# A change to a kernel

A Trainium2 kernel in raw Bass. Each change is traced through the code before it is run; then its result is given, and at the end why.

## The inputs

From the reference program:

~~~python
kernel_name = 'mk_adaln_attn_ffn_d1_seqx_r4_1d57a6'
~~~

The reference program's inputs, by name, type and shape:

~~~text
x: float32 [32, 64, 1024]
cond_128: float32 [32, 128]
fside_S_0: float32 [64]
L0_cond_W0: float32 [128, 128]
L0_cond_b0: float32 [128]
L0_cond_W1: float32 [128, 128]
L0_cond_b1: float32 [128]
L0_cond_W2: float32 [128, 8]
L0_cond_b2: float32 [8]
L0_cond_weight: float32 [8, 64, 64, 1]
L0_cond_bias_k: float32 [8, 64]
L0_attn_Wqkv: float32 [1024, 1088]
L0_attn_Wo: float32 [1024, 1024]
L0_cond2_weight: float32 [64, 16, 9]
L0_cond2_c_weight: float32 [64, 128]
L0_ffn_weight: float32 [1024, 1024]
L0_ffn_lora_A: float32 [8, 1024, 16]
L0_ffn_lora_B: float32 [8, 16, 1024]
L0_ffn_gw1: float32 [32, 1024]
L0_ffn_gb1: float32 [32]
L0_ffn_ln_gamma: float32 [32]
L0_ffn_ln_beta: float32 [32]
L0_ffn_gw2: float32 [8, 32]
L0_ffn_gb2: float32 [8]
~~~

## The kernel

This version passes the check below. Parts that the changes do not touch are left out, as marked.

~~~python
from contextlib import ExitStack
import numpy as np
import concourse.bass as bass
from concourse import mybir
F32 = mybir.dt.float32
F32R = mybir.dt.float32r
ALU = mybir.AluOpType
ACT = mybir.ActivationFunctionType
AX = mybir.AxisListType
P = 128
BS, CH, L = 32, 64, 1024
PAIRS = BS // 2
KC = L // P
NH, HD = 32, 32
QKV = NH * HD + 2 * HD
EX = 8
R = 16
GH = 4 * EX
LG = EX * R + GH
TAPS, PH = 9, 4
LP = L // PH
N_TOK = BS * CH
CAPACITY = int(3.0 * N_TOK / EX)
HALF = 1024
NEG = -1e30
N_COND = 10
COND_ATT = 4
COND_ROWS = 8
COND_AGG = 5
GATE_VAR = 7
GATE_GAP = 24
GATE_STEPS = 29
def wait_past(eng, semaphore, value):
    if not isinstance(value, int) or value > 0:
        eng.wait_ge(semaphore, value)
def build(nc, xt, xp, emb_t, c_w0, c_b0, c_w1, c_b1, c_w2, c_b2, c_w, c_bk, wq, wkv, wo, tab, ident_d,
          conv_w, cw_t, fside, ffn_w, lg_w, lora_b, gate_c, out):
    agg_d = nc.dram_tensor("agg_d", (BS, CH, CH), F32, kind="Internal").ap()
    aggb_d = nc.dram_tensor("aggb_d", (PAIRS, P), F32, kind="Internal").ap()
    ctxb_d = nc.dram_tensor("ctxb_d", (PAIRS, P), F32, kind="Internal").ap()
    x1_d = nc.dram_tensor("x1_d", (PAIRS, P, L), F32, kind="Internal").ap()
    ctx = ExitStack()
    with ctx:
        def sb(name, shape, dt=F32, stack=ctx):
            return stack.enter_context(nc.sbuf_tensor(name, shape, dt))
        def sem(name):
            return ctx.enter_context(nc.semaphore(name))
        w_hi = sb("w_hi", [P, KC, L], F32R)
        w_lo = sb("w_lo", [P, KC, L], F32R)
        stage = sb("stage", [P, 2, L])
        ident = sb("ident", [P, P])
        wc = sb("wc", [P, 2, 3, P])
        a_mem = ExitStack()
        early = ExitStack()
        cw_sb = sb("cw_sb", [EX, CH * CH], F32, early)
        agg_sb = sb("agg_sb", [BS, CH * CH], F32, early)
        early.close()
        wo_hi = sb("wo_hi", [P, KC, L], F32R, a_mem)
        wo_lo = sb("wo_lo", [P, KC, L], F32R, a_mem)
        x_hi = sb("x_hi", [P, KC, P], F32R, a_mem)
        x_lo = sb("x_lo", [P, KC, P], F32R, a_mem)
        tab_sb = sb("tab_sb", [P, NH, CH], F32, a_mem)
        sc = sb("sc", [P, NH, CH], F32, a_mem)
        pt = sb("pt", [P, NH // 2, P], F32, a_mem)
        qt = sb("qt", [P, KC, P], F32, a_mem)
        xt_sb = sb("xt_sb", [P, KC, P], F32, a_mem)
        y = sb("y", [P, L], F32, a_mem)
        wkv_sb = sb("wkv_sb", [P, KC, 2 * HD], F32, a_mem)
        bdk = sb("bdk", [P, 2, 4, CH], F32, a_mem)
        bdagg = sb("bdagg", [P, 2, 2, CH], F32, a_mem)
        bdv = sb("bdv", [P, 2, 2 * HD], F32, a_mem)
        aggb = sb("aggb", [P, P], F32, a_mem)
        yk4 = sb("yk4", [P, 4, HD], F32, a_mem)
        yv = sb("yv", [P, HD], F32, a_mem)
        ones = sb("ones", [P, P], F32, a_mem)
        cs_q = sb("cs_q", [P, KC + 1], F32, a_mem)
# ... lines 77 to 92 left out
        early = ExitStack()
        wsum = sb("wsum", [P, QKV], F32, early)
        wsumk4 = sb("wsumk4", [P, 4, HD], F32, early)
        emb_sb = sb("emb_sb", [P, BS], F32, early)
        cwt_sb = sb("cwt_sb", [P, CH], F32, early)
        w0_sb = sb("w0_sb", [P, P], F32, early)
        w1_sb = sb("w1_sb", [P, P], F32, early)
        early.close()
        at_hi = sb("at_hi", [P, KC, P], F32R, a_mem)
        at_lo = sb("at_lo", [P, KC, P], F32R, a_mem)
        xres = sb("xres", [P, L], F32, a_mem)
        a_mem.close()
        acc = sb("acc", [P, PAIRS, L])
        x4 = sb("x4", [P, 4, LP + 2])
        ctxb = sb("ctxb", [P, P])
        cv = sb("cv", [P, 2, KC, P])
        cv_hi = sb("cv_hi", [P, 2, KC, P], F32R)
        cv_lo = sb("cv_lo", [P, 2, KC, P], F32R)
        lgw = sb("lgw", [P, KC, LG])
        x1r = sb("x1r", [P, L])
        tmp_a = sb("tmp_a", [P, PAIRS, EX * R])
        gc = sb("gc", [P, 3 * GH + EX * GH + 2 * EX])
        g_in = sb("g_in", [P, GH])
# ... lines 116 to 129 left out
        tmpw = sb("tmpw", [P, 2, EX * R])
        tt_sb = sb("tt_sb", [P, 2, P])
        rows3 = "p a b -> p (a b)"
        places = [stage[:, 0, :], stage[:, 1, :], sc[:, 0:16, :].rearrange(rows3), sc[:, 16:32, :].rearrange(rows3),
                  pt[:, 0:8, :].rearrange(rows3), pt[:, 8:16, :].rearrange(rows3), xres[:],
                  xt_sb[:].rearrange(rows3), y[:]]
        PLACE = [0, 1, 2, 3, 4, 5, 0, 1] + [6, 0, 1, 6, 0, 1, 6, 0] + [1, 0, 7, 8, 1, 0, 7, 8]
        def before_in_place(n):
            return max((m for m in range(n) if PLACE[m] == PLACE[n]), default=None)
        def landed(eng, n):
            eng.wait_ge(ld_stage[PLACE[n]], 16 * (PLACE[:n + 1].count(PLACE[n])))
        slot = [ctx.enter_context(nc.psum_tensor(f"slot{i}", [P, HALF], F32)) for i in range(3)]
        bank6 = ctx.enter_context(nc.psum_tensor("bank6", [P, 512], F32))
        bank7 = ctx.enter_context(nc.psum_tensor("bank7", [P, 512], F32))
        ld_cond, ld_const, ld_late = sem("ld_cond"), sem("ld_const"), sem("ld_late")
        ld_wkv = sem("ld_wkv")
# ... lines 146 to 149 left out
        agg_act, agg_dve = sem("agg_act"), sem("agg_dve")
        w_hi_done, w_lo_done, w_sum_done = sem("w_hi_done"), sem("w_lo_done"), sem("w_sum_done")
        wsum_kv, cs_psum, cs_ready = sem("wsum_kv"), sem("cs_psum"), sem("cs_ready")
        x_hi_ready, x_lo_ready, y_psum, y_ready = sem("x_hi_ready"), sem("x_lo_ready"), sem("y_psum"), sem("y_ready")
        qt_psum, qt_ready, vv_psum = sem("qt_psum"), sem("qt_ready"), sem("vv_psum")
        aggb_picked, bdv_ready = sem("aggb_picked"), sem("bdv_ready")
        score_psum, score_ready, max_ready = sem("score_psum"), sem("score_ready"), sem("max_ready")
        shifted, exp_ready, sum_ready = sem("shifted"), sem("exp_ready"), sem("sum_ready")
        rsum_ready, prob_ready, pt_psum, pt_ready = sem("rsum_ready"), sem("prob_ready"), sem("pt_psum"), sem("pt_ready")
        at_psum, at_hi_ready, at_lo_ready = sem("at_psum"), sem("at_hi_ready"), sem("at_lo_ready")
        wo_psum, x1_ready = sem("wo_psum"), sem("x1_ready")
        ld_b, ld_x4, ld_ctx, ld_x1r, st_out = sem("ld_b"), sem("ld_x4"), sem("ld_ctx"), sem("ld_x1r"), sem("st_out")
        pads_zero, conv_psum, cv_ready = sem("pads_zero"), sem("conv_psum"), sem("cv_ready")
        cv_hi_ready, cv_lo_ready, lg_psum, lg_ready = sem("cv_hi_ready"), sem("cv_lo_ready"), sem("lg_psum"), sem("lg_ready")
        main_psum, acc_ready = sem("main_psum"), sem("acc_ready")
# ... lines 165 to 167 left out
        LAST = PAIRS - 1
        flat = "p a b -> p (a b)"
        block = ctx.enter_context(nc.Block())
        @block.sync
        def _(sp):
            sp.dma_start(xt_sb[:], xt[0]).then_inc(ld_xt, 16)
            conds = ((emb_sb[:], emb_t), (w0_sb[:], c_w0), (b01_sb[:, 0:1], c_b0), (w1_sb[:], c_w1),
                     (b01_sb[:, 1:2], c_b1), (w2_sb[:], c_w2), (b2_sb[:], c_b2), (bk_sb[:], c_bk),
                     (cwt_sb[:], cw_t), (fs_sb[:], fside))
            assert len(conds) == N_COND
            for t, s in conds:
                sp.dma_start(t, s).then_inc(ld_cond, 16)
            sp.dma_start(ident[:], ident_d).then_inc(ld_const, 16)
            sp.dma_start(cw_sb[:], c_w).then_inc(ld_const, 16)
            def stage_in(n, src):
                m = before_in_place(n)
                if m is not None:
                    sp.wait_ge(w_hi_done, m + 1)
                    sp.wait_ge(w_lo_done, m + 1)
                    if m < KC:
                        sp.wait_ge(w_sum_done, m + 1)
                sp.dma_start(places[PLACE[n]], src).then_inc(ld_stage[PLACE[n]], 16)
            for c in range(KC):
                stage_in(c, wq[c])
            sp.dma_start(wkv_sb[:], wkv).then_inc(ld_wkv, 16)
            sp.wait_ge(agg_act, 2)
            sp.wait_ge(agg_dve, 2)
            sp.dma_start(agg_d.rearrange("b i o -> b (i o)"), agg_sb[:]).then_inc(st_rows, 16)
# ... lines 196 to 200 left out
            def load_agg(n):
                for b in range(2):
                    for r in range(2):
                        sp.dma_start(bdagg[CH * b:CH * b + CH, b, r, :], agg_d[2 * n + b]).then_inc(ld_agg, 16)
                sp.dma_start(aggb[:], aggb_d[n].partition_broadcast(P)).then_inc(ld_aggb, 16)
            load_agg(0)
            for c in range(3):
                stage_in(KC + c, wo[c])
            sp.dma_start(tab_sb[:], tab).then_inc(ld_late, 16)
            sp.dma_start(wc[:], conv_w).then_inc(ld_late, 16)
            def next_x(n):
                sp.wait_ge(y_psum, n)
                sp.dma_start(xt_sb[:], xt[n]).then_inc(ld_xt, 16)
            def next_agg(n):
                sp.wait_ge(vv_psum, n)
                sp.wait_ge(qt_ready, n)
                load_agg(n)
            def residual(n):
                wait_past(sp, st_x1, 16 * n)
                sp.dma_start(xres[:], xp[n]).then_inc(ld_xres, 16)
            def store_x1(n):
                sp.wait_ge(x1_ready, n + 1)
                sp.dma_start(x1_d[n], xres[:]).then_inc(st_x1, 16)
# ... lines 224 to 230 left out
            def a_loads(i):
                next_agg(i + 1)
                residual(i - 1)
                next_x(i + 2)
                store_x1(i - 1)
# ... lines 236 to 238 left out
            next_agg(LAST)
            residual(LAST - 2)
            for c in range(4):
                if c == 2:
                    sp.wait_ge(y_psum, PAIRS)
                if c == 3:
                    sp.wait_ge(qt_psum, PAIRS)
                stage_in(2 * KC + c, ffn_w[c])
            store_x1(LAST - 2)
            residual(LAST - 1)
            def load_x4(n):
                for ph in range(PH):
                    sp.dma_start(x4[32 * ph:32 * ph + 32, :, 1:LP + 1],
                                 x1_d[n][:, LP * ph:LP * ph + LP].rearrange("(g c) l -> c g l", g=4)
                                 ).then_inc(ld_x4, 16)
            def load_ctx(n):
                sp.dma_start(ctxb[:], ctxb_d[n].partition_broadcast(P)).then_inc(ld_ctx, 16)
            sp.wait_ge(pads_zero, 1)
            load_x4(0)
            load_ctx(0)
            for c in range(4, KC):
                stage_in(2 * KC + c, ffn_w[c])
            store_x1(LAST - 1)
            residual(LAST)
            sp.wait_ge(conv_psum, 1)
            sp.dma_start(lgw[:], lg_w).then_inc(ld_b, 16)
            sp.dma_start(gc[:], gate_c).then_inc(ld_b, 16)
            sp.dma_start(x1r[:], x1_d[0]).then_inc(ld_x1r, 16)
            sp.wait_ge(st_x1, 32)
            load_x4(1)
            sp.wait_ge(cv_ready, 1)
            load_ctx(1)
            store_x1(LAST)
            sp.wait_ge(st_x1, 16 * PAIRS)
            sp.dma_start(lb_sb[:], lora_b).then_inc(ld_b, 16)
            def b_next(n):
                sp.wait_ge(conv_psum, n)
                load_x4(n)
                sp.wait_ge(cv_ready, n)
                load_ctx(n)
            def b_residual(n):
                sp.wait_ge(acc_ready, n)
                sp.dma_start(x1r[:], x1_d[n]).then_inc(ld_x1r, 16)
            with sp.Fori(1, LAST) as i:
                b_next(i + 1)
                b_residual(i)
            b_residual(LAST)
            with sp.Fori(0, PAIRS) as i:
                sp.wait_ge(out_ready, i + 1)
                sp.dma_start(out[i], acc[:, bass.ds(i, 1), :].rearrange("p a n -> p (a n)")).then_inc(st_out, 16)
            sp.wait_ge(st_out, 16 * PAIRS)
        @block.tensor
        def _(pe):
            def split_product(dst, a_hi, a_lo, b_hi, b_lo, before=lambda c: None):
                for c in range(KC):
                    before(c)
                    for t, (a, b) in enumerate(((a_hi, b_hi), (a_hi, b_lo), (a_lo, b_hi))):
                        for k in range(2):
                            m = pe.matmul(dst[:, 512 * k:512 * k + 512], a(c), b[:, c, 512 * k:512 * k + 512],
                                          start=(c == 0 and t == 0), stop=(c == KC - 1 and t == 2))
                return m
            pe.wait_ge(ld_cond, 16 * N_COND)
            pe.matmul(bank7[:, 0:BS], w0_sb[:], emb_sb[:], start=True, stop=True).then_inc(cond_pe, 1)
            pe.wait_ge(cond_act, 1)
            pe.matmul(bank7[:, BS:2 * BS], w1_sb[:], h_sb[:, 0, :], start=True, stop=True).then_inc(cond_pe, 1)
# ... lines 304 to 322 left out
            def products(n, before=lambda c: None):
                pe.wait_ge(x_hi_ready, n + 1)
                pe.wait_ge(x_lo_ready, n + 1)
                split_product(slot[2], lambda c: x_hi[:, c, :], lambda c: x_lo[:, c, :], w_hi, w_lo, before)
                for c in range(KC):
                    m = pe.matmul(bank6[:, 0:2 * HD], xt_sb[:, c, :], wkv_sb[:, c, :],
                                  start=(c == 0), stop=(c == KC - 1))
                m.then_inc(y_psum, 1)
            def mix_q(n):
                pe.wait_ge(y_ready, n + 1)
                pe.wait_ge(ld_agg, 64 * (n + 1))
                for c in range(KC):
                    pe.matmul(slot[2][:, P * c:P * c + P].rearrange("p (b o) -> p b o", b=2),
                              y[:, P * c:P * c + P], bdagg[:, :, 0, :], start=True, stop=True)
                pe.matmul(bank6[:, P:2 * P].rearrange("p (b o) -> p b o", b=2), yk4[:, :, :].rearrange(flat),
                          bdagg[:, :, 0, :], start=True, stop=True).then_inc(qt_psum, 1)
            def mix_v(n):
                for b in range(2):
                    m = pe.matmul(bank7[:, HD * b:HD * b + HD], bdagg[:, b, :, :].rearrange(flat), yv[:],
                                  start=True, stop=True)
                m.then_inc(vv_psum, 1)
# ... lines 344 to 359 left out
            def attend(i):
                pe.wait_ge(pt_ready, 2 * i + 2)
                pe.wait_ge(bdv_ready, i + 1)
                for b in range(2):
                    for eo in range(2):
                        m = pe.matmul(slot[2][CH * eo:CH * eo + CH, 512 * b:512 * b + 512]
                                      .rearrange("p (c t) -> p c t", c=KC), bdv[:, b, :],
                                      pt[:, eo::2, CH * b:CH * b + CH], start=True, stop=True)
                m.then_inc(at_psum, 1)
            def project(n):
                pe.wait_ge(at_hi_ready, n + 1)
                pe.wait_ge(at_lo_ready, n + 1)
                split_product(slot[1], lambda c: at_hi[:, c, :], lambda c: at_lo[:, c, :], wo_hi, wo_lo
                              ).then_inc(wo_psum, 1)
            def chunk_split(c):
                pe.wait_ge(w_hi_done, c + 1)
                pe.wait_ge(w_lo_done, c + 1)
            pe.wait_ge(agg_act, 2)
            pe.wait_ge(ld_wkv, 16)
            products(0, chunk_split)
            pe.wait_ge(wsum_kv, 2)
            pe.wait_ge(w_sum_done, KC)
# ... lines 382 to 415 left out
            pe.wait_ge(at_lo_ready, LAST)
            attend(LAST)
            def conv(n):
                pe.wait_ge(ld_x4, 64 * (n + 1))
                for g in range(4):
                    for j in range(2):
                        for s in range(3):
                            m = pe.matmul(slot[0][:, 512 * j:512 * j + 512].rearrange("p (a t) -> p a t", a=PH)
                                          [:, :, 32 * g:32 * g + 32],
                                          x4[:, g, P * j + s:P * j + s + P], wc[:, g % 2, s, :],
                                          start=(s == 0), stop=(s == 2))
                m.then_inc(conv_psum, 1)
            def gate_and_lora(n, u):
                pe.wait_ge(cv_ready, n + 1)
                wait_past(pe, lg_ready, n)
                for c in range(KC):
                    m = pe.matmul(bank6[:, 0:LG], cv[:, u, c, :], lgw[:, c, :], start=(c == 0), stop=(c == KC - 1))
                m.then_inc(lg_psum, 1)
            def dense(n, u):
                pe.wait_ge(cv_hi_ready, n + 1)
                pe.wait_ge(cv_lo_ready, n + 1)
                wait_past(pe, acc_ready, n)
                split_product(slot[1], lambda c: cv_hi[:, u, c, :], lambda c: cv_lo[:, u, c, :], w_hi, w_lo
                              ).then_inc(main_psum, 1)
            pe.wait_ge(ld_late, 32)
            conv(0)
            project(LAST)
            chunk_split(3 * KC - 1)
            pe.wait_ge(ld_b, 32)
            def two_pairs(i):
                for u in range(2):
                    pe.wait_ge(cv_ready, 2 * i + u + 1)
                    conv(2 * i + u + 1)
                    gate_and_lora(2 * i + u, u)
                    dense(2 * i + u, u)
# ... lines 451 to 484 left out
        def _(act):
            act.wait_ge(ld_xt, 16)
            act.activation(x_hi[:], xt_sb[:], ACT.Copy).then_inc(x_hi_ready, 1)
            act.wait_ge(ld_cond, 16 * N_COND)
            for t in range(2):
# ... lines 490 to 493 left out
            act.activation(att[:], att[:], ACT.Exp, bias=att_s[:, 0:1], accum_out=att_s[:, 1:2]).then_inc(cond_act, 1)
            def split_hi(n, dst, c):
                landed(act, n)
                act.activation(dst[:, c, :], places[PLACE[n]], ACT.Copy).then_inc(w_hi_done, 1)
            def x_high(n):
                act.wait_ge(ld_xt, 16 * (n + 1))
                act.activation(x_hi[:], xt_sb[:], ACT.Copy).then_inc(x_hi_ready, 1)
            def y_copy(n):
                act.wait_ge(y_psum, n + 1)
                act.activation(y[:], slot[2][:], ACT.Copy)
                act.activation(yk4[:], bank6[:, 0:HD].unsqueeze(1).to_broadcast([P, 4, HD]), ACT.Copy)
                act.activation(yv[:], bank6[:, HD:2 * HD], ACT.Copy).then_inc(y_ready, 1)
            def exps(i):
                for hh in range(2):
                    act.wait_ge(shifted, 2 * i + hh + 1)
                    half = sc[:, 16 * hh:16 * hh + 16, :]
                    act.activation(half, half, ACT.Exp).then_inc(exp_ready, 1)
            def pt_copy(i):
                for hh in range(2):
                    act.wait_ge(pt_psum, 2 * i + hh + 1)
                    act.activation(pt[:, 8 * hh:8 * hh + 8, :], slot[hh][:].rearrange("p (h t) -> p h t", h=8),
                                   ACT.Copy).then_inc(pt_ready, 1)
            def at_high(i):
                act.wait_ge(at_psum, i + 1)
                act.activation(at_hi[:, :, :].rearrange("p c (b t) -> p b c t", b=2),
                               slot[2][:].rearrange("p (b c t) -> p b c t", b=2, c=KC), ACT.Copy
                               ).then_inc(at_hi_ready, 1)
            for c in range(2):
                split_hi(c, w_hi, c)
            for g in (0, 2):
                act.wait_ge(cond_pe, COND_AGG + g + 1)
                act.activation(agg_sb[:, HALF * g:HALF * g + HALF], slot[g % 3][0:BS, :], ACT.Copy
                               ).then_inc(agg_act, 1)
            for c in range(2, KC):
                split_hi(c, w_hi, c)
            y_copy(0)
            x_high(1)
            exps(0)
# ... lines 532 to 538 left out
            def pair(i):
                exps(i)
                y_copy(i + 1)
                pt_copy(i)
                x_high(i + 2)
                at_high(i)
# ... lines 545 to 547 left out
            y_copy(LAST)
            pt_copy(LAST - 1)
            for c in range(4):
                split_hi(2 * KC + c, w_hi, c)
            at_high(LAST - 1)
            exps(LAST)
            for c in range(4, KC):
                split_hi(2 * KC + c, w_hi, c)
            pt_copy(LAST)
            at_high(LAST)
            def conv_high(n, u):
                act.wait_ge(cv_ready, n + 1)
                act.activation(cv_hi[:, u, :, :], cv[:, u, :, :], ACT.Copy).then_inc(cv_hi_ready, 1)
            def lg_copy(n):
                act.wait_ge(lg_psum, n + 1)
                wait_past(act, gate_dve, GATE_STEPS * n)
                act.activation(tmp_a[:, bass.ds(n, 1), :], bank6[:, 0:EX * R].unsqueeze(1), ACT.Copy)
                act.activation(g_in[:], bank6[:, EX * R:LG], ACT.Copy).then_inc(lg_ready, 1)
            def gate_parts(n):
                act.wait_ge(gate_dve, GATE_STEPS * n + GATE_VAR)
                act.activation(g_s[:, 2:3], g_s[:, 1:2], ACT.Sqrt).then_inc(gate_act, 1)
                act.wait_ge(gate_dve, GATE_STEPS * n + GATE_GAP)
                act.activation(g_s[:, 5:6], g_s[:, 4:5], ACT.Exp).then_inc(gate_act, 1)
# ... lines 571 to 587 left out
            def turned_copy(i):
                for u in range(2):
                    act.wait_ge(tt_psum, 2 * i + u + 1)
                    wait_past(act, lb_psum, 2 * i)
                    act.activation(tt_sb[:, u, :], turned[u][:, 0:P], ACT.Copy).then_inc(tt_ready, 1)
# ... lines 593 to 599 left out
            def x_low(n):
                pool.wait_ge(x_hi_ready, n + 1)
                pool.tensor_tensor(x_lo[:], xt_sb[:], x_hi[:].bitcast(F32), ALU.subtract).then_inc(x_lo_ready, 1)
# ... lines 603 to 628 left out
            def conv_low(n, u):
                pool.wait_ge(cv_hi_ready, n + 1)
                pool.tensor_tensor(cv_lo[:, u, :, :], cv[:, u, :, :], cv_hi[:, u, :, :].bitcast(F32), ALU.subtract
                                   ).then_inc(cv_lo_ready, 1)
# ... lines 633 to 637 left out
            def weigh(n, u):
                pool.tensor_tensor(tmpw[:, u, :].rearrange("p (a e r) -> p a e r", a=1, r=R),
                                   tmp_a[:, bass.ds(n, 1), :].rearrange("p a (e r) -> p a e r", r=R),
                                   wmix[:, bass.ds(n, 1), :].unsqueeze(3).to_broadcast([P, 1, EX, R]), ALU.mult
                                   ).then_inc(tmpw_ready, 1)
# ... lines 643 to 649 left out
        def _(dve):
            def cond(ins, value):
                ins.then_inc(cond_dve, 1)
                dve.wait_ge(cond_dve, value)
# ... lines 654 to 662 left out
            dve.wait_ge(cond_pe, COND_AGG)
            dve.tensor_copy(rows[:, 0, :], bank7[0:BS, 192:192 + CH]).then_inc(cond_dve, 1)
            dve.tensor_copy(rows[:, 1, :], bank7[0:BS, 320:320 + CH]).then_inc(cond_dve, 1)
            dve.tensor_copy(aggb_c[:], bank7[:, 256:256 + BS]).then_inc(cond_dve, 1)
            def split_lo(n, dst_hi, dst_lo, c):
                dve.wait_ge(w_hi_done, n + 1)
                dve.tensor_tensor(dst_lo[:, c, :], places[PLACE[n]], dst_hi[:, c, :].bitcast(F32), ALU.subtract
                                  ).then_inc(w_lo_done, 1)
            split_lo(0, w_hi, w_lo, 0)
            split_lo(1, w_hi, w_lo, 1)
            for g in (1, 3):
                dve.wait_ge(cond_pe, COND_AGG + g + 1)
                dve.tensor_copy(agg_sb[:, HALF * g:HALF * g + HALF], slot[g % 3][0:BS, :]).then_inc(agg_dve, 1)
            for c in range(2, KC):
                split_lo(c, w_hi, w_lo, c)
            dve.wait_ge(ld_wkv, 16)
            dve.tensor_reduce(wsum[:, L:QKV], wkv_sb[:].rearrange("p c n -> p n c"), AX.X, ALU.add).then_inc(wsum_kv, 1)
            dve.wait_ge(wsum_kv, 1)
            dve.tensor_copy(wsumk4[:], wsum[:, L:L + HD].unsqueeze(1).to_broadcast([P, 4, HD])).then_inc(wsum_kv, 1)
            dve.wait_ge(cs_psum, 1)
            dve.tensor_copy(cs_q[:], bank7[:, 128:128 + KC + 1]).then_inc(cs_ready, 1)
            dve.tensor_copy(cs_v[:], bank7[:, 160:160 + HD]).then_inc(cs_ready, 1)
            dve.wait_ge(cs_ready, 2)
            def mixed_q(n):
                dve.wait_ge(qt_psum, n + 1)
                dve.wait_ge(ld_aggb, 16 * (n + 1))
                for c in range(KC):
                    dve.scalar_tensor_tensor(out=qt[:, c, :], in0=aggb[:], scalar=cs_q[:, c:c + 1],
                                             in1=slot[2][:, P * c:P * c + P], op0=ALU.mult, op1=ALU.add)
                for j in range(4):
                    q = slice(32 * j, 32 * j + 32)
                    last = dve.scalar_tensor_tensor(
                        out=bdk[q, :, j, :], in0=aggb[q, :].rearrange("p (b k) -> p b k", b=2),
                        scalar=cs_q[q, KC:KC + 1], in1=bank6[q, P:2 * P].rearrange("p (b k) -> p b k", b=2),
                        op0=ALU.mult, op1=ALU.add)
                last.then_inc(qt_ready, 1)
            def mixed_v(n):
                dve.wait_ge(vv_psum, n + 1)
                dve.tensor_copy(aggb_p[:], aggb_c[:, bass.ds(2 * n, 2)]).then_inc(aggb_picked, 1)
                dve.wait_ge(aggb_picked, n + 1)
                for b in range(2):
                    for r in range(2):
                        q = slice(CH * r, CH * r + CH)
                        last = dve.scalar_tensor_tensor(
                            out=bdv[q, b, HD * r:HD * r + HD], in0=cs_v[q, :], scalar=aggb_p[q, b:b + 1],
                            in1=bank7[q, HD * b:HD * b + HD], op0=ALU.mult, op1=ALU.add)
                last.then_inc(bdv_ready, 1)
            dve.wait_ge(zeroed, 4)
            dve.wait_ge(cond_dve, COND_ROWS)
            dve.wait_ge(ld_late, 32)
            mixed_q(0)
            mixed_v(0)
            def softmax_parts(i):
                for hh in range(2):
                    half = sc[:, 16 * hh:16 * hh + 16, :]
                    dve.wait_ge(score_psum, 2 * i + hh + 1)
                    dve.scalar_tensor_tensor(out=half, in0=slot[hh][:].rearrange("p (h k) -> p h k", h=16),
                                             scalar=HD ** -0.5, in1=tab_sb[:, 16 * hh:16 * hh + 16, :],
                                             op0=ALU.mult, op1=ALU.add).then_inc(score_ready, 1)
                    dve.wait_ge(score_ready, 2 * i + hh + 1)
                    dve.tensor_reduce(mx[:, 16 * hh:16 * hh + 16], half, AX.X, ALU.max).then_inc(max_ready, 1)
                for hh in range(2):
                    half = sc[:, 16 * hh:16 * hh + 16, :]
                    dve.wait_ge(exp_ready, 2 * i + hh + 1)
                    dve.tensor_reduce(sm[:, 16 * hh:16 * hh + 16], half, AX.X, ALU.add).then_inc(sum_ready, 1)
                    dve.wait_ge(sum_ready, 2 * i + hh + 1)
                    dve.reciprocal(rs[:, 16 * hh:16 * hh + 16], sm[:, 16 * hh:16 * hh + 16]).then_inc(rsum_ready, 1)
            def residual(n):
                dve.wait_ge(wo_psum, n + 1)
                dve.wait_ge(ld_xres, 16 * (n + 1))
                dve.tensor_tensor(xres[:], slot[1][:], xres[:], ALU.add).then_inc(x1_ready, 1)
            def at_low(i):
                dve.wait_ge(at_hi_ready, i + 1)
                split = "p c (b t) -> p b c t"
                dve.tensor_tensor(at_lo[:, :, :].rearrange(split, b=2),
                                  slot[2][:].rearrange("p (b c t) -> p b c t", b=2, c=KC),
                                  at_hi[:, :, :].bitcast(F32).rearrange(split, b=2), ALU.subtract
                                  ).then_inc(at_lo_ready, 1)
# ... lines 741 to 751 left out
                mixed_v(i + 1)
            softmax_parts(LAST - 1)
            mixed_q(LAST)
            dve.memset(x4[:, :, 0:1], 0.0)
            dve.memset(x4[:, :, LP + 1:LP + 2], 0.0).then_inc(pads_zero, 1)
            for c in range(4):
                split_lo(2 * KC + c, w_hi, w_lo, c)
            residual(LAST - 2)
            at_low(LAST - 1)
            mixed_v(LAST)
            softmax_parts(LAST)
            for c in range(4, KC):
                split_lo(2 * KC + c, w_hi, w_lo, c)
            residual(LAST - 1)
            at_low(LAST)
            def conv_sum(n, u):
                dve.wait_ge(conv_psum, n + 1)
                dve.wait_ge(ld_ctx, 16 * (n + 1))
                dve.tensor_tensor(cv[:, u, :, :], slot[0][:].rearrange("p (c t) -> p c t", c=KC),
                                  ctxb[:].unsqueeze(1).to_broadcast([P, KC, P]), ALU.add).then_inc(cv_ready, 1)
            def dense_sum(n):
                dve.wait_ge(main_psum, n + 1)
                dve.wait_ge(ld_x1r, 16 * (n + 1))
                dve.tensor_tensor(acc[:, bass.ds(n, 1), :], slot[1][:].unsqueeze(1), x1r[:].unsqueeze(1), ALU.add
                                  ).then_inc(acc_ready, 1)
# ... lines 777 to 783 left out
                def step(ins):
                    steps[0] += 1
                    ins.then_inc(gate_dve, 1)
                    dve.wait_ge(gate_dve, GATE_STEPS * n + steps[0])
# ... lines 788 to 858 left out
def _phased(a):
    return a.reshape(*a.shape[:-1], LP, PH).swapaxes(-1, -2).reshape(a.shape)
def _layout(i):
# ... lines 862 to 872 left out
    a["c_b2"] = np.tile(i["L0_cond_b2"], (BS, 1))
# ... lines 874 to 882 left out
    a["tab"] = np.concatenate([tab, tab]).astype(np.float32)
    a["ident_d"] = np.eye(P, dtype=np.float32)
    w = i["L0_cond2_weight"]
    cw = np.zeros((PH, 32, 2, 3, PH, 32), np.float32)
    for s in range(3):
        for qi in range(PH):
            for po in range(PH):
                t = 4 * (s - 1) + qi - po + TAPS // 2
                if 0 <= t < TAPS:
                    for g in range(4):
                        at = 16 * (g % 2)
                        cw[qi, at:at + 16, g // 2, s, po, at:at + 16] = w[16 * g:16 * g + 16, :, t].T
    a["conv_w"] = cw.reshape(P, 2, 3, P)
    a["cw_t"] = i["L0_cond2_c_weight"].T
    a["fside"] = i["fside_S_0"].reshape(1, CH)
    def in_rows(m):
        return m.reshape(2, P, PH, -1).transpose(1, 0, 2, 3).reshape(P, KC, -1)
    a["ffn_w"] = in_rows(_phased(i["L0_ffn_weight"].T)).transpose(1, 0, 2)
    lora_a = i["L0_ffn_lora_A"].transpose(1, 0, 2).reshape(L, EX * R)
    a["lg_w"] = in_rows(np.concatenate([lora_a, i["L0_ffn_gw1"].T], 1))
    a["lora_b"] = _phased(i["L0_ffn_lora_B"].reshape(EX * R, L))
    a["gate_c"] = np.tile(np.concatenate([i["L0_ffn_gb1"], i["L0_ffn_ln_gamma"], i["L0_ffn_ln_beta"],
# ... lines 905 to 907 left out
def kernel(**inputs):
# ... lines 909 to 913 left out
    for name, a in host.items():
        arrays[f"in_{name}"] = a
        args[name] = nc.dram_tensor(f"in_{name}", a.shape, mybir.dt.from_np(a.dtype), kind="ExternalInput").ap()
    out = nc.dram_tensor("out_0", (PAIRS, P, L), F32, kind="ExternalOutput").ap()
# ... lines 918 to 921 left out
~~~

## The check

Each version is built for the chip and then run in the instruction-level simulator with its race detector on. The run must end, and the outputs must be finite and agree with the reference within bounds. A version can fail by a data race, a semaphore race, a deadlock, NaN or inf, wrong values, a read of memory that it has not written, or a refusal by the build. The simulator fills memory that was never written with NaN and refuses most reads of bytes that still belong to an earlier tile.

## Change 1, to the kernel above

~~~diff
--- before.py
+++ after.py
@@ -17,8 +17,11 @@
 R = 16
 GH = 4 * EX
 LG = EX * R + GH
-TAPS, PH = 9, 4
+TAPS, PH = 9, 8
 LP = L // PH
+GROUPS = 4
+GC = CH // GROUPS
+Y_CUT = 416
 N_TOK = BS * CH
 CAPACITY = int(3.0 * N_TOK / EX)
 HALF = 1024
@@ -45,11 +48,17 @@
             return stack.enter_context(nc.sbuf_tensor(name, shape, dt))
         def sem(name):
             return ctx.enter_context(nc.semaphore(name))
-        w_hi = sb("w_hi", [P, KC, L], F32R)
-        w_lo = sb("w_lo", [P, KC, L], F32R)
-        stage = sb("stage", [P, 2, L])
+        weights = ExitStack()
+        wq_hi = sb("wq_hi", [P, KC, QKV], F32R, weights)
+        wq_lo = sb("wq_lo", [P, KC, QKV], F32R, weights)
+        weights.close()
+        wd_hi = sb("wd_hi", [P, KC, L], F32R)
+        wd_lo = sb("wd_lo", [P, KC, L], F32R)
+        wc = sb("wc", [P, GROUPS, 2, P])
+        assert 2 * QKV == 2 * L + P
+        stage = sb("stage", [P, L])
+        x8 = sb("x8", [P, 2 * GROUPS, LP + 1])
         ident = sb("ident", [P, P])
-        wc = sb("wc", [P, 2, 3, P])
         a_mem = ExitStack()
         early = ExitStack()
         cw_sb = sb("cw_sb", [EX, CH * CH], F32, early)
@@ -57,6 +66,9 @@
         early.close()
         wo_hi = sb("wo_hi", [P, KC, L], F32R, a_mem)
         wo_lo = sb("wo_lo", [P, KC, L], F32R, a_mem)
+        late = ExitStack()
+        spare = sb("spare", [P, L], F32, late)
+        late.close()
         x_hi = sb("x_hi", [P, KC, P], F32R, a_mem)
         x_lo = sb("x_lo", [P, KC, P], F32R, a_mem)
         tab_sb = sb("tab_sb", [P, NH, CH], F32, a_mem)
@@ -65,7 +77,6 @@
         qt = sb("qt", [P, KC, P], F32, a_mem)
         xt_sb = sb("xt_sb", [P, KC, P], F32, a_mem)
         y = sb("y", [P, L], F32, a_mem)
-        wkv_sb = sb("wkv_sb", [P, KC, 2 * HD], F32, a_mem)
         bdk = sb("bdk", [P, 2, 4, CH], F32, a_mem)
         bdagg = sb("bdagg", [P, 2, 2, CH], F32, a_mem)
         bdv = sb("bdv", [P, 2, 2 * HD], F32, a_mem)
@@ -95,6 +106,7 @@
         wsumk4 = sb("wsumk4", [P, 4, HD], F32, early)
         emb_sb = sb("emb_sb", [P, BS], F32, early)
         cwt_sb = sb("cwt_sb", [P, CH], F32, early)
+        wkv_sb = sb("wkv_sb", [P, KC, 2 * HD], F32, early)
         w0_sb = sb("w0_sb", [P, P], F32, early)
         w1_sb = sb("w1_sb", [P, P], F32, early)
         early.close()
@@ -103,7 +115,6 @@
         xres = sb("xres", [P, L], F32, a_mem)
         a_mem.close()
         acc = sb("acc", [P, PAIRS, L])
-        x4 = sb("x4", [P, 4, LP + 2])
         ctxb = sb("ctxb", [P, P])
         cv = sb("cv", [P, 2, KC, P])
         cv_hi = sb("cv_hi", [P, 2, KC, P], F32R)
@@ -130,10 +141,10 @@
         tmpw = sb("tmpw", [P, 2, EX * R])
         tt_sb = sb("tt_sb", [P, 2, P])
         rows3 = "p a b -> p (a b)"
-        places = [stage[:, 0, :], stage[:, 1, :], sc[:, 0:16, :].rearrange(rows3), sc[:, 16:32, :].rearrange(rows3),
+        places = [stage[:], x8[:].rearrange(rows3)[:, 0:L], sc[:, 0:16, :].rearrange(rows3), sc[:, 16:32, :].rearrange(rows3),
                   pt[:, 0:8, :].rearrange(rows3), pt[:, 8:16, :].rearrange(rows3), xres[:],
-                  xt_sb[:].rearrange(rows3), y[:]]
-        PLACE = [0, 1, 2, 3, 4, 5, 0, 1] + [6, 0, 1, 6, 0, 1, 6, 0] + [1, 0, 7, 8, 1, 0, 7, 8]
+                  xt_sb[:].rearrange(rows3), y[:], spare[:]]
+        PLACE = [0, 1, 2, 3, 4, 5, 0, 1] + [6, 0, 1, 6, 0, 1, 6, 0] + [0, 7, 9, 8, 0, 7, 9, 8]
         def before_in_place(n):
             return max((m for m in range(n) if PLACE[m] == PLACE[n]), default=None)
         def landed(eng, n):
@@ -150,6 +161,7 @@
         agg_act, agg_dve = sem("agg_act"), sem("agg_dve")
         w_hi_done, w_lo_done, w_sum_done = sem("w_hi_done"), sem("w_lo_done"), sem("w_sum_done")
         wsum_kv, cs_psum, cs_ready = sem("wsum_kv"), sem("cs_psum"), sem("cs_ready")
+        wkv_hi_done, wkv_lo_done, kv_ready = sem("wkv_hi_done"), sem("wkv_lo_done"), sem("kv_ready")
         x_hi_ready, x_lo_ready, y_psum, y_ready = sem("x_hi_ready"), sem("x_lo_ready"), sem("y_psum"), sem("y_ready")
         qt_psum, qt_ready, vv_psum = sem("qt_psum"), sem("qt_ready"), sem("vv_psum")
         aggb_picked, bdv_ready = sem("aggb_picked"), sem("bdv_ready")
@@ -158,7 +170,7 @@
         rsum_ready, prob_ready, pt_psum, pt_ready = sem("rsum_ready"), sem("prob_ready"), sem("pt_psum"), sem("pt_ready")
         at_psum, at_hi_ready, at_lo_ready = sem("at_psum"), sem("at_hi_ready"), sem("at_lo_ready")
         wo_psum, x1_ready = sem("wo_psum"), sem("x1_ready")
-        ld_b, ld_x4, ld_ctx, ld_x1r, st_out = sem("ld_b"), sem("ld_x4"), sem("ld_ctx"), sem("ld_x1r"), sem("st_out")
+        ld_b, ld_x8, ld_ctx, ld_x1r, st_out = sem("ld_b"), sem("ld_x8"), sem("ld_ctx"), sem("ld_x1r"), sem("st_out")
         pads_zero, conv_psum, cv_ready = sem("pads_zero"), sem("conv_psum"), sem("cv_ready")
         cv_hi_ready, cv_lo_ready, lg_psum, lg_ready = sem("cv_hi_ready"), sem("cv_lo_ready"), sem("lg_psum"), sem("lg_ready")
         main_psum, acc_ready = sem("main_psum"), sem("acc_ready")
@@ -177,6 +189,7 @@
             assert len(conds) == N_COND
             for t, s in conds:
                 sp.dma_start(t, s).then_inc(ld_cond, 16)
+            sp.dma_start(wkv_sb[:], wkv).then_inc(ld_wkv, 16)
             sp.dma_start(ident[:], ident_d).then_inc(ld_const, 16)
             sp.dma_start(cw_sb[:], c_w).then_inc(ld_const, 16)
             def stage_in(n, src):
@@ -189,7 +202,6 @@
                 sp.dma_start(places[PLACE[n]], src).then_inc(ld_stage[PLACE[n]], 16)
             for c in range(KC):
                 stage_in(c, wq[c])
-            sp.dma_start(wkv_sb[:], wkv).then_inc(ld_wkv, 16)
             sp.wait_ge(agg_act, 2)
             sp.wait_ge(agg_dve, 2)
             sp.dma_start(agg_d.rearrange("b i o -> b (i o)"), agg_sb[:]).then_inc(st_rows, 16)
@@ -207,7 +219,6 @@
             for c in range(3):
                 stage_in(KC + c, wo[c])
             sp.dma_start(tab_sb[:], tab).then_inc(ld_late, 16)
-            sp.dma_start(wc[:], conv_w).then_inc(ld_late, 16)
             def next_x(n):
                 sp.wait_ge(y_psum, n)
                 sp.dma_start(xt_sb[:], xt[n]).then_inc(ld_xt, 16)
@@ -239,23 +250,25 @@
             next_agg(LAST)
             residual(LAST - 2)
             for c in range(4):
-                if c == 2:
+                if c == 1:
                     sp.wait_ge(y_psum, PAIRS)
                 if c == 3:
                     sp.wait_ge(qt_psum, PAIRS)
                 stage_in(2 * KC + c, ffn_w[c])
             store_x1(LAST - 2)
             residual(LAST - 1)
-            def load_x4(n):
-                for ph in range(PH):
-                    sp.dma_start(x4[32 * ph:32 * ph + 32, :, 1:LP + 1],
-                                 x1_d[n][:, LP * ph:LP * ph + LP].rearrange("(g c) l -> c g l", g=4)
-                                 ).then_inc(ld_x4, 16)
+            def load_x8(n):
+                for qi in range(PH):
+                    ph, first = (qi + PH // 2) % PH, int(qi < PH // 2)
+                    sp.dma_start(x8[GC * qi:GC * qi + GC, :, first:first + LP],
+                                 x1_d[n][:, LP * ph:LP * ph + LP].rearrange("(g c) l -> c g l", c=GC)
+                                 ).then_inc(ld_x8, 16)
             def load_ctx(n):
                 sp.dma_start(ctxb[:], ctxb_d[n].partition_broadcast(P)).then_inc(ld_ctx, 16)
             sp.wait_ge(pads_zero, 1)
-            load_x4(0)
+            load_x8(0)
             load_ctx(0)
+            sp.dma_start(wc[:], conv_w).then_inc(ld_late, 16)
             for c in range(4, KC):
                 stage_in(2 * KC + c, ffn_w[c])
             store_x1(LAST - 1)
@@ -265,7 +278,7 @@
             sp.dma_start(gc[:], gate_c).then_inc(ld_b, 16)
             sp.dma_start(x1r[:], x1_d[0]).then_inc(ld_x1r, 16)
             sp.wait_ge(st_x1, 32)
-            load_x4(1)
+            load_x8(1)
             sp.wait_ge(cv_ready, 1)
             load_ctx(1)
             store_x1(LAST)
@@ -273,7 +286,7 @@
             sp.dma_start(lb_sb[:], lora_b).then_inc(ld_b, 16)
             def b_next(n):
                 sp.wait_ge(conv_psum, n)
-                load_x4(n)
+                load_x8(n)
                 sp.wait_ge(cv_ready, n)
                 load_ctx(n)
             def b_residual(n):
@@ -293,10 +306,14 @@
                 for c in range(KC):
                     before(c)
                     for t, (a, b) in enumerate(((a_hi, b_hi), (a_hi, b_lo), (a_lo, b_hi))):
-                        for k in range(2):
-                            m = pe.matmul(dst[:, 512 * k:512 * k + 512], a(c), b[:, c, 512 * k:512 * k + 512],
+                        at = 0
+                        for d in dst:
+                            m = pe.matmul(d, a(c), b[:, c, at:at + d.shape[1]],
                                           start=(c == 0 and t == 0), stop=(c == KC - 1 and t == 2))
+                            at += d.shape[1]
                 return m
+            def banks(s):
+                return [slot[s][:, 0:512], slot[s][:, 512:1024]]
             pe.wait_ge(ld_cond, 16 * N_COND)
             pe.matmul(bank7[:, 0:BS], w0_sb[:], emb_sb[:], start=True, stop=True).then_inc(cond_pe, 1)
             pe.wait_ge(cond_act, 1)
@@ -323,18 +340,18 @@
             def products(n, before=lambda c: None):
                 pe.wait_ge(x_hi_ready, n + 1)
                 pe.wait_ge(x_lo_ready, n + 1)
-                split_product(slot[2], lambda c: x_hi[:, c, :], lambda c: x_lo[:, c, :], w_hi, w_lo, before)
-                for c in range(KC):
-                    m = pe.matmul(bank6[:, 0:2 * HD], xt_sb[:, c, :], wkv_sb[:, c, :],
-                                  start=(c == 0), stop=(c == KC - 1))
-                m.then_inc(y_psum, 1)
+                split_product([slot[2][:, 0:Y_CUT], slot[2][:, 512:512 + Y_CUT], bank6[:, 0:QKV - 2 * Y_CUT]],
+                              lambda c: x_hi[:, c, :], lambda c: x_lo[:, c, :], wq_hi, wq_lo, before
+                              ).then_inc(y_psum, 1)
             def mix_q(n):
                 pe.wait_ge(y_ready, n + 1)
                 pe.wait_ge(ld_agg, 64 * (n + 1))
                 for c in range(KC):
+                    if c == 2 * Y_CUT // P:
+                        pe.wait_ge(kv_ready, n + 1)
                     pe.matmul(slot[2][:, P * c:P * c + P].rearrange("p (b o) -> p b o", b=2),
                               y[:, P * c:P * c + P], bdagg[:, :, 0, :], start=True, stop=True)
-                pe.matmul(bank6[:, P:2 * P].rearrange("p (b o) -> p b o", b=2), yk4[:, :, :].rearrange(flat),
+                pe.matmul(bank6[:, 2 * P:3 * P].rearrange("p (b o) -> p b o", b=2), yk4[:, :, :].rearrange(flat),
                           bdagg[:, :, 0, :], start=True, stop=True).then_inc(qt_psum, 1)
             def mix_v(n):
                 for b in range(2):
@@ -369,13 +386,14 @@
             def project(n):
                 pe.wait_ge(at_hi_ready, n + 1)
                 pe.wait_ge(at_lo_ready, n + 1)
-                split_product(slot[1], lambda c: at_hi[:, c, :], lambda c: at_lo[:, c, :], wo_hi, wo_lo
+                split_product(banks(1), lambda c: at_hi[:, c, :], lambda c: at_lo[:, c, :], wo_hi, wo_lo
                               ).then_inc(wo_psum, 1)
             def chunk_split(c):
                 pe.wait_ge(w_hi_done, c + 1)
                 pe.wait_ge(w_lo_done, c + 1)
             pe.wait_ge(agg_act, 2)
-            pe.wait_ge(ld_wkv, 16)
+            pe.wait_ge(wkv_hi_done, 1)
+            pe.wait_ge(wkv_lo_done, 1)
             products(0, chunk_split)
             pe.wait_ge(wsum_kv, 2)
             pe.wait_ge(w_sum_done, KC)
@@ -416,14 +434,11 @@
             pe.wait_ge(at_lo_ready, LAST)
             attend(LAST)
             def conv(n):
-                pe.wait_ge(ld_x4, 64 * (n + 1))
-                for g in range(4):
-                    for j in range(2):
-                        for s in range(3):
-                            m = pe.matmul(slot[0][:, 512 * j:512 * j + 512].rearrange("p (a t) -> p a t", a=PH)
-                                          [:, :, 32 * g:32 * g + 32],
-                                          x4[:, g, P * j + s:P * j + s + P], wc[:, g % 2, s, :],
-                                          start=(s == 0), stop=(s == 2))
+                pe.wait_ge(ld_x8, 16 * PH * (n + 1))
+                for g in range(2 * GROUPS):
+                    for s in range(2):
+                        m = pe.matmul(slot[0][:].rearrange("p (a t) -> p a t", a=PH)[:, :, GC * g:GC * g + GC],
+                                      x8[:, g, s:s + LP], wc[:, g % GROUPS, s, :], start=(s == 0), stop=(s == 1))
                 m.then_inc(conv_psum, 1)
             def gate_and_lora(n, u):
                 pe.wait_ge(cv_ready, n + 1)
@@ -435,7 +450,7 @@
                 pe.wait_ge(cv_hi_ready, n + 1)
                 pe.wait_ge(cv_lo_ready, n + 1)
                 wait_past(pe, acc_ready, n)
-                split_product(slot[1], lambda c: cv_hi[:, u, c, :], lambda c: cv_lo[:, u, c, :], w_hi, w_lo
+                split_product(banks(1), lambda c: cv_hi[:, u, c, :], lambda c: cv_lo[:, u, c, :], wd_hi, wd_lo
                               ).then_inc(main_psum, 1)
             pe.wait_ge(ld_late, 32)
             conv(0)
@@ -494,15 +509,19 @@
             act.activation(att[:], att[:], ACT.Exp, bias=att_s[:, 0:1], accum_out=att_s[:, 1:2]).then_inc(cond_act, 1)
             def split_hi(n, dst, c):
                 landed(act, n)
-                act.activation(dst[:, c, :], places[PLACE[n]], ACT.Copy).then_inc(w_hi_done, 1)
+                act.activation(dst[:, c, 0:L], places[PLACE[n]], ACT.Copy).then_inc(w_hi_done, 1)
             def x_high(n):
                 act.wait_ge(ld_xt, 16 * (n + 1))
                 act.activation(x_hi[:], xt_sb[:], ACT.Copy).then_inc(x_hi_ready, 1)
             def y_copy(n):
                 act.wait_ge(y_psum, n + 1)
-                act.activation(y[:], slot[2][:], ACT.Copy)
-                act.activation(yk4[:], bank6[:, 0:HD].unsqueeze(1).to_broadcast([P, 4, HD]), ACT.Copy)
-                act.activation(yv[:], bank6[:, HD:2 * HD], ACT.Copy).then_inc(y_ready, 1)
+                act.activation(y[:, 0:2 * Y_CUT].rearrange("p (k n) -> p k n", k=2),
+                               slot[2][:].rearrange("p (k n) -> p k n", k=2)[:, :, 0:Y_CUT], ACT.Copy
+                               ).then_inc(y_ready, 1)
+                k_at = L - 2 * Y_CUT
+                act.activation(y[:, 2 * Y_CUT:L], bank6[:, 0:k_at], ACT.Copy)
+                act.activation(yk4[:], bank6[:, k_at:k_at + HD].unsqueeze(1).to_broadcast([P, 4, HD]), ACT.Copy)
+                act.activation(yv[:], bank6[:, k_at + HD:k_at + 2 * HD], ACT.Copy).then_inc(kv_ready, 1)
             def exps(i):
                 for hh in range(2):
                     act.wait_ge(shifted, 2 * i + hh + 1)
@@ -518,14 +537,16 @@
                 act.activation(at_hi[:, :, :].rearrange("p c (b t) -> p b c t", b=2),
                                slot[2][:].rearrange("p (b c t) -> p b c t", b=2, c=KC), ACT.Copy
                                ).then_inc(at_hi_ready, 1)
+            act.wait_ge(ld_wkv, 16)
+            act.activation(wq_hi[:, :, L:QKV], wkv_sb[:], ACT.Copy).then_inc(wkv_hi_done, 1)
             for c in range(2):
-                split_hi(c, w_hi, c)
+                split_hi(c, wq_hi, c)
             for g in (0, 2):
                 act.wait_ge(cond_pe, COND_AGG + g + 1)
                 act.activation(agg_sb[:, HALF * g:HALF * g + HALF], slot[g % 3][0:BS, :], ACT.Copy
                                ).then_inc(agg_act, 1)
             for c in range(2, KC):
-                split_hi(c, w_hi, c)
+                split_hi(c, wq_hi, c)
             y_copy(0)
             x_high(1)
             exps(0)
@@ -548,11 +569,11 @@
             y_copy(LAST)
             pt_copy(LAST - 1)
             for c in range(4):
-                split_hi(2 * KC + c, w_hi, c)
+                split_hi(2 * KC + c, wd_hi, c)
             at_high(LAST - 1)
             exps(LAST)
             for c in range(4, KC):
-                split_hi(2 * KC + c, w_hi, c)
+                split_hi(2 * KC + c, wd_hi, c)
             pt_copy(LAST)
             at_high(LAST)
             def conv_high(n, u):
@@ -666,16 +687,18 @@
             dve.tensor_copy(aggb_c[:], bank7[:, 256:256 + BS]).then_inc(cond_dve, 1)
             def split_lo(n, dst_hi, dst_lo, c):
                 dve.wait_ge(w_hi_done, n + 1)
-                dve.tensor_tensor(dst_lo[:, c, :], places[PLACE[n]], dst_hi[:, c, :].bitcast(F32), ALU.subtract
+                dve.tensor_tensor(dst_lo[:, c, 0:L], places[PLACE[n]], dst_hi[:, c, 0:L].bitcast(F32), ALU.subtract
                                   ).then_inc(w_lo_done, 1)
-            split_lo(0, w_hi, w_lo, 0)
-            split_lo(1, w_hi, w_lo, 1)
+            dve.wait_ge(wkv_hi_done, 1)
+            dve.tensor_tensor(wq_lo[:, :, L:QKV], wkv_sb[:], wq_hi[:, :, L:QKV].bitcast(F32), ALU.subtract
+                              ).then_inc(wkv_lo_done, 1)
+            split_lo(0, wq_hi, wq_lo, 0)
+            split_lo(1, wq_hi, wq_lo, 1)
             for g in (1, 3):
                 dve.wait_ge(cond_pe, COND_AGG + g + 1)
                 dve.tensor_copy(agg_sb[:, HALF * g:HALF * g + HALF], slot[g % 3][0:BS, :]).then_inc(agg_dve, 1)
             for c in range(2, KC):
-                split_lo(c, w_hi, w_lo, c)
-            dve.wait_ge(ld_wkv, 16)
+                split_lo(c, wq_hi, wq_lo, c)
             dve.tensor_reduce(wsum[:, L:QKV], wkv_sb[:].rearrange("p c n -> p n c"), AX.X, ALU.add).then_inc(wsum_kv, 1)
             dve.wait_ge(wsum_kv, 1)
             dve.tensor_copy(wsumk4[:], wsum[:, L:L + HD].unsqueeze(1).to_broadcast([P, 4, HD])).then_inc(wsum_kv, 1)
@@ -693,7 +716,7 @@
                     q = slice(32 * j, 32 * j + 32)
                     last = dve.scalar_tensor_tensor(
                         out=bdk[q, :, j, :], in0=aggb[q, :].rearrange("p (b k) -> p b k", b=2),
-                        scalar=cs_q[q, KC:KC + 1], in1=bank6[q, P:2 * P].rearrange("p (b k) -> p b k", b=2),
+                        scalar=cs_q[q, KC:KC + 1], in1=bank6[q, 2 * P:3 * P].rearrange("p (b k) -> p b k", b=2),
                         op0=ALU.mult, op1=ALU.add)
                 last.then_inc(qt_ready, 1)
             def mixed_v(n):
@@ -709,7 +732,7 @@
                 last.then_inc(bdv_ready, 1)
             dve.wait_ge(zeroed, 4)
             dve.wait_ge(cond_dve, COND_ROWS)
-            dve.wait_ge(ld_late, 32)
+            dve.wait_ge(ld_late, 16)
             mixed_q(0)
             mixed_v(0)
             def softmax_parts(i):
@@ -752,16 +775,16 @@
                 mixed_v(i + 1)
             softmax_parts(LAST - 1)
             mixed_q(LAST)
-            dve.memset(x4[:, :, 0:1], 0.0)
-            dve.memset(x4[:, :, LP + 1:LP + 2], 0.0).then_inc(pads_zero, 1)
+            dve.memset(x8[0:CH, :, 0:1], 0.0)
+            dve.memset(x8[CH:P, :, LP:LP + 1], 0.0).then_inc(pads_zero, 1)
             for c in range(4):
-                split_lo(2 * KC + c, w_hi, w_lo, c)
+                split_lo(2 * KC + c, wd_hi, wd_lo, c)
             residual(LAST - 2)
             at_low(LAST - 1)
             mixed_v(LAST)
             softmax_parts(LAST)
             for c in range(4, KC):
-                split_lo(2 * KC + c, w_hi, w_lo, c)
+                split_lo(2 * KC + c, wd_hi, wd_lo, c)
             residual(LAST - 1)
             at_low(LAST)
             def conv_sum(n, u):
@@ -883,20 +906,19 @@
     a["tab"] = np.concatenate([tab, tab]).astype(np.float32)
     a["ident_d"] = np.eye(P, dtype=np.float32)
     w = i["L0_cond2_weight"]
-    cw = np.zeros((PH, 32, 2, 3, PH, 32), np.float32)
-    for s in range(3):
+    cw = np.zeros((PH, GC, GROUPS, 2, PH, GC), np.float32)
+    for s in range(2):
         for qi in range(PH):
             for po in range(PH):
-                t = 4 * (s - 1) + qi - po + TAPS // 2
+                t = PH * s + qi - po
                 if 0 <= t < TAPS:
-                    for g in range(4):
-                        at = 16 * (g % 2)
-                        cw[qi, at:at + 16, g // 2, s, po, at:at + 16] = w[16 * g:16 * g + 16, :, t].T
-    a["conv_w"] = cw.reshape(P, 2, 3, P)
+                    for g in range(GROUPS):
+                        cw[qi, :, g, s, po, :] = w[GC * g:GC * g + GC, :, t].T
+    a["conv_w"] = cw.reshape(P, GROUPS, 2, P)
     a["cw_t"] = i["L0_cond2_c_weight"].T
     a["fside"] = i["fside_S_0"].reshape(1, CH)
     def in_rows(m):
-        return m.reshape(2, P, PH, -1).transpose(1, 0, 2, 3).reshape(P, KC, -1)
+        return m.reshape(LP, PH, -1)
     a["ffn_w"] = in_rows(_phased(i["L0_ffn_weight"].T)).transpose(1, 0, 2)
     lora_a = i["L0_ffn_lora_A"].transpose(1, 0, 2).reshape(L, EX * R)
     a["lg_w"] = in_rows(np.concatenate([lora_a, i["L0_ffn_gw1"].T], 1))
~~~

### Trace

1. The hunks, in order.
- Constants: PH 4→8 (LP = 128), GROUPS = 4, GC = 16, Y_CUT = 416.
- Memory: `wq_hi`/`wq_lo` [P,8,1088] are closed, then `wd_hi`/`wd_lo` and `wc` [P,4,2,128] take their place. `stage` halves and `x8` [P,8,129] doubles as place 1. `spare` is laid after `wo_lo` and closed. `wkv_sb` moves to `early`; `x4` goes.
- PLACE: the last eight become 0,7,9,8,0,7,9,8.
- Semaphores: `wkv_hi_done`, `wkv_lo_done` and `kv_ready` are new, and `ld_x4` becomes `ld_x8`.
- SP: `wkv` loads early, `wc` loads late, the `y_psum` wait moves to c == 1, and `load_x8` replaces `load_x4`.
- PE: `split_product` takes a list of destinations, `products` covers 1088 columns, `mix_q` waits on `kv_ready` and writes bank6 256:384, and `conv` issues 16 matmuls.
- ACT and DVE: wkv split, `y_copy` in parts, `ld_late` 16, pads in `x8`.
- Host: `cw` and `in_rows`.

2. Do `wd` and `wc` overwrite live `wq`? `wq` takes 2·8·1088·4 = 69632 bytes; `wd` 65536 plus `wc` 4096 gives the same. ACT writes `wd_hi` only after `y_copy(LAST)`, which waits `y_psum` 16, so all `products` are done. DVE follows `w_hi_done` 17. SP loads `wc` after `sp.wait_ge(y_psum, PAIRS)` at c == 1. The overlap is ordered.

3. Is `ld_late` ambiguous? `tab` gives 16. `wc` is issued after `pads_zero`, which DVE raises long after passing its wait for 16. PE waits 32 before `conv(0)`. Both waits have one meaning.

4. `products`: the pieces are 416, 416 and 1088 − 832 = 256 columns. They go to slot[2] 0:416, slot[2] 512:928 and bank6 0:256, each inside one bank. The last piece reads `wq` columns 832:1088; columns 1024:1088 come from the wkv split, covered by `wkv_hi_done` and `wkv_lo_done`. Every byte is written first.

5. `y_copy` and `mix_q`: `y` 0:832 is ready at `y_ready`; c = 0..5 read up to 768. At c = 832 // 128 = 6 PE waits `kv_ready`, which follows `y` 832:1024, `yk4` and `yv`. The bank6 write at 256:384 also comes after that wait, so ACT has left bank6. DVE reads the same 2P:3P. This holds.

6. `early` now totals 4352 + 512 + 128 + 256 + 2048 + 512 + 512 = 8320 bytes. `at_hi` and `at_lo` take 8192, so the last 128 bytes of `w1_sb` lie under `xres`. The first write of `xres` is stage 8, without a place wait, but SP has passed `agg_act` 2 and `agg_dve` 2, which come after PE's `w1_sb` matmul. No clash there.

7. `x8` as place 1: its last stage use is n = 13. DVE's pads come after the `wo` chunks; where DVE issues `split_lo(13)` is left out. SP reaches `load_x8(0)` after `pads_zero`. For qi < 4, phase qi+4 goes to columns 1:129 with pad column 0; for qi ≥ 4, phase qi−4 goes to 0:128 with pad column 128. Both pads match the memsets on 0:64 and 64:128. PE's count is 16·8·(n+1), matching eight DMAs.

8. Convolution arithmetic: row qi, column l holds time 8l + qi − 4. With column t+s and output time 8t+po, the tap is 8s + qi − po, the host's formula. `in_rows` as (128, 8) matches `cv` rows t and chunks po. Values agree on the printed lines.

9. Where does each `conv` matmul write? The destination is `slot[0][:].rearrange("p (a t) -> p a t", a=PH)[:, :, GC * g:GC * g + GC]`. The slot is [P, 1024] fp32, 4096 bytes, two banks of 2 KiB. With a = 8 and t = 128 the pattern is 8 runs of 16 at step 128. For g = 0, the starts are 0, 128, 256, 384 in the first bank and 512, 640, 768, 896 in the second. For g = 7, they run from 112 to 1008, again four in each. The old loop confined each matmul to `512 * j:512 * j + 512`. Only 128 elements are written, so the 512-column limit is kept, but the Trainium skill's PSUM page says a single matmul on trn2 can target only one bank; multi-bank outputs belong to a later chip. All 16 matmuls of every `conv(n)` break this. The addresses are static, so a build check can see them.

10. Would the numbers survive if it were let through? `start` clears the bits of the bank of the start address only. The start matmul overwrites its own elements and s = 1 adds, so finite right values are conceivable. The legality is what fails.

11. Place 9: where does `spare` lie? After `wo_hi` and `wo_lo`, at offset 65536 of the a_mem base, 4096 bytes, the same as `x_hi`. Stage 18 writes it after `y_psum` 16, so `x_hi` is dead.

12. What else begins at that offset? After `a_mem.close()`, `acc` takes 16·1024·4 = 65536 bytes, and with `x4` removed `ctxb` comes next, at offset 65536: the first 512 bytes of `spare`. SP issues `load_ctx(0)` and then `for c in range(4, KC): stage_in(2 * KC + c, ...)`. Stage 22 is place 9 with m = 18, so it waits `w_hi_done` and `w_lo_done` 19 only. Nothing waits for `ld_ctx` between the two DMAs, and the skill says DMAs on one queue are not ordered in completion. Both write `ctxb`'s bytes. Later `conv_sum(0)` waits `ld_ctx` 16 and would read weights from stage 22 instead of the context bias. Before the change `x4` held that offset and `ctxb` lay in `x_lo`, which was not a place.

13. Is the earlier use closed? `load_ctx(0)` against the readers of stage 18: `store_x1(LAST - 2)` waits `x1_ready` 14, which follows DVE `split_lo(18)`. That side is ordered; the stage 22 side is not.

14. Remaining places: stages 16 and 20 on `stage`, 17 and 21 on `xt_sb`, 19 and 23 on `y` all have their waits. Space in phase A changes by +1056 − 2048 bytes and in phase B by +1056 − 4128, so no growth. Parts of `_layout` and `kernel` are left out.

15. Weighing: two faults stand. The two-bank matmul output in `conv` breaks a stated hardware rule in static operands and would be met at build. The `ctxb`/`spare` overlap is a write-write race between two DMAs, met only in simulation. The forecast is refusal by the build, with the data race next if the builder does not check bank crossing.

Verdict before the run: the build refuses it (chance of passing: 7 in 100).

### Result

The version failed with a data race.

~~~text
RaceCondition: Single-core race (core 0)
WRITE(spare) without proper synchronization with prior op WRITE(ctxb) that updates ld_ctx to 16, but this WRITE only waited on ld_ctx >= 0. Both are SDMA packets (numbered per (queue, engine) ring, over the whole run, in the order their producers registered them): prior is packets on HWDGE queue of SP (qSPDynamicHW) engines 0,1,2,3,4,5,6,7,8,9,10,11,12,13,14,15 (#170 on engine 0); current is packets on HWDGE queue of SP (qSPDynamicHW) engines 0,1,2,3,4,5,6,7,8,9,10,11,12,13,14,15 (#174 on engine 0): same ring (engine 0), but no packet from #170 up to (not including) #174 carries DMB or WB, and [cut]
Prior Instruction I-225 :  SP DMACopy out=[dt.float32@ctxb_set:[[128, 128], [1, 128]]] in=[dt.float32@ctxb_d_set:[[0, 128], [1, 128]]] queue=qSPDynamicHW mode=Copy oob_is_err=True cce_op=AluOpType.bypass single_packet=False ant_dge_precooked=True  update:S[ld_ctx]+=16
Current Instruction I-235 :  SP DMACopy wait:S[w_lo_done]>=19 out=[dt.float32@spare_set:[[1024, 128], [1, 1024]]] in=[dt.float32@in_ffn_w_set+786432:[[1024, 128], [1, 1024]]] queue=qSPDynamicHW mode=Copy oob_is_err=True cce_op=AluOpType.bypass single_packet=False ant_dge_precooked=True  update:S[ld_stage9]+=16
~~~

## Trying a fix

Step 12 found this. I-225 is `load_ctx(0)`, raising `ld_ctx` to 16; I-235 is stage 22 into `spare`, waiting only `w_lo_done` 19. The message is cut after "and". A repair must load the context after both readers of stage 22; a wait on `ld_ctx` would still let weights overwrite it.

~~~diff
--- before.py
+++ after.py
@@ -268,9 +268,9 @@
             sp.wait_ge(pads_zero, 1)
             load_x8(0)
-            load_ctx(0)
             sp.dma_start(wc[:], conv_w).then_inc(ld_late, 16)
             for c in range(4, KC):
                 stage_in(2 * KC + c, ffn_w[c])
             store_x1(LAST - 1)
+            load_ctx(0)
             residual(LAST)
             sp.wait_ge(conv_psum, 1)
~~~

`store_x1(LAST - 1)` waits `x1_ready` 15, which DVE raises after `split_lo(23)`, so both readers of stage 22 are done before `load_ctx(0)`. Counts and space stay as they were. Only `conv_sum(0)` needs that load, and nothing before it on SP waits for that sum, so no cycle appears. The main risk is `conv`, whose outputs span two PSUM banks: this build let them through, but the simulator may object. Left-out layout lines are a smaller risk. Chance of passing: 72 in 100.

The patched version stopped with an error in the simulator.

~~~text

~~~

### A second try, on top of the first

The run no longer reports the race between `ctxb` and `spare`, so the first fault seems gone and another one it hid now shows. The new message is empty and names no instruction, so its cause is inferred. The likely one is step 9's: each `conv` matmul writes `slot[0]` through eight runs of 16 at step 128. Runs 0 to 3 start below column 512 and runs 4 to 7 at or above it, so one output covers two PSUM banks. The Trainium skill's PSUM page allows one bank per matmul. No `conv` ran before I-235's race stopped the first version. A repair can give each bank its own start and accumulation: output phases 4j to 4j+3 lie in bank j and take weight columns 64j to 64j+63. No other printed matmul output crosses a bank.

~~~diff
--- before.py
+++ after.py
@@ -437,7 +437,10 @@
                 pe.wait_ge(ld_x8, 16 * PH * (n + 1))
                 for g in range(2 * GROUPS):
-                    for s in range(2):
-                        m = pe.matmul(slot[0][:].rearrange("p (a t) -> p a t", a=PH)[:, :, GC * g:GC * g + GC],
-                                      x8[:, g, s:s + LP], wc[:, g % GROUPS, s, :], start=(s == 0), stop=(s == 1))
+                    for j in range(2):
+                        for s in range(2):
+                            m = pe.matmul(slot[0][:, 512 * j:512 * j + 512].rearrange("p (a t) -> p a t", a=PH // 2)
+                                          [:, :, GC * g:GC * g + GC],
+                                          x8[:, g, s:s + LP], wc[:, g % GROUPS, s, 64 * j:64 * j + 64],
+                                          start=(s == 0), stop=(s == 1))
                 m.then_inc(conv_psum, 1)
             def gate_and_lora(n, u):
~~~

Each output is now four runs of 16 in one bank, 64 elements against 64 weight columns, and the start and stop pair stays adjacent. The host order of `cw`, output phase before channel, makes the halves match. The matmuls per `conv` rise from 16 to 32, but only the last raises `conv_psum`, so counts hold. The empty message leaves room for a different cause, and phase B beyond this point is still unproven; that uncertainty outweighs any risk in the split. Chance of passing: 72 in 100.

The patched version passed the check.

The run confirms that the moved `load_ctx(0)` and the split `conv` pass together, though not on a chip; the empty message never tied the stop to `conv`, and the split was not run alone. The patch cures both faults. It gives up the 16-matmul `conv` and an earlier context load. Waiting for `w_hi_done` and `w_lo_done` 23 before `load_ctx(0)` would also serve, if both stand after the staging loop; at the old place SP would wait for splits of a stage 22 that it had not issued. Try 1's "must" is too strong: a place for stage 22 that shares no bytes with `ctxb` would remove this race too. Try 1's "waiting only `w_lo_done` 19" fits the message, but `stage_in` also waits for `w_hi_done` 19.

## Why change 1 failed

Before the change `x4` began where `spare` now lies, and `ctxb` lay in `x_lo`, which is no staging place. The change removed `x4`, which moved `ctxb` to that offset, and laid the new staging place `spare` over the same bytes.

By the DMA page of the Trainium skill, one engine or queue does not order two DMAs, so either can land last. Weights would then be added as context, or the context would corrupt the staged chunk. A chip would be harmed too.

The second rule is the PSUM page's: one matmul targets one bank. The old loop kept it with `512 * j:512 * j + 512`. The build accepted the wider output; with the race gone the simulator stopped, and with one bank per matmul it passed.

The trace in hindsight. Step 12 found the exact pair, bytes and missing wait. Step 9 found the two-bank output and its rule. Step 15 went wrong over where the faults would be met: `conv` "would be met at build", when the build did not refuse that operand. Step 15 took a hardware rule for a check of the builder, though it allowed that the builder might not check. The second run stopped in the simulator with an empty message, and the patched version, with the output split by bank, passed; that points to `conv`.

Step 15 also ranked the overlap too low and called it "met only in simulation". Nothing orders those two DMAs on a chip either. Stage 22 is issued after `load_ctx(0)` with no wait on `ld_ctx`, and `conv_sum(0)` reads those bytes later, so the printed code made that fault certain. It also comes first: PE reaches `conv(0)` only after `attend(LAST)`, which waits for `pt_copy(LAST)`, and ACT does that copy after it has split stage 22.

The recounted sizes in steps 2, 6 and 14 hold.

To carry over. When a buffer is added to or removed from a stack-allocated layout, recompute which live buffers and staging places now overlap, and require that the earlier contents have landed and been read by their last reader before a DMA overwrites the shared bytes; a wait on `ld_ctx` alone would still let stage 22 overwrite the context before `conv_sum(0)` reads it. A matmul output over two banks breaks the trn2 rule and needs mending, but this build did not refuse it, so it should not outrank in the forecast a certain race that is met first.
